# A change to a kernel

A Trainium2 kernel in raw Bass. Each change is traced through the code before it is run; then its result is given, and at the end why.

## The inputs

From the reference program:

~~~python
kernel_name = 'mk_dlrm_tower_d1_rec_r8_3a2b06'
~~~

The reference program's inputs, by name, type and shape:

~~~text
r_dense_features: float32 [512, 128]
ids: int32 [512, 26]
tbl_0: float32 [1000, 128]
tbl_1: float32 [12500, 128]
tbl_2: float32 [1250, 128]
tbl_3: float32 [1000, 128]
tbl_4: float32 [12500, 128]
tbl_5: float32 [1250, 128]
tbl_6: float32 [1000, 128]
tbl_7: float32 [125000, 128]
tbl_8: float32 [12500, 128]
tbl_9: float32 [1250, 128]
tbl_10: float32 [1250, 128]
tbl_11: float32 [1250, 128]
tbl_12: float32 [1250, 128]
tbl_13: float32 [12500, 128]
tbl_14: float32 [1250, 128]
tbl_15: float32 [1250, 128]
tbl_16: float32 [12500, 128]
tbl_17: float32 [12500, 128]
tbl_18: float32 [1000, 128]
tbl_19: float32 [1250, 128]
tbl_20: float32 [12500, 128]
tbl_21: float32 [1000, 128]
tbl_22: float32 [1250, 128]
tbl_23: float32 [12500, 128]
tbl_24: float32 [1000, 128]
tbl_25: float32 [1250, 128]
W_top1: float32 [607, 512]
b_top1: float32 [512]
W_top2: float32 [512, 256]
b_top2: float32 [256]
W_top3: float32 [256, 1]
~~~

## The kernel

This version passes the check below.

~~~python
import numpy as np
import concourse.bass as bass
from concourse import mybir
from contextlib import ExitStack
FP32 = mybir.dt.float32
FP32R = mybir.dt.float32r
BF16 = mybir.dt.bfloat16
INT32 = mybir.dt.int32
UINT32 = mybir.dt.uint32
ACT = mybir.ActivationFunctionType
ALU = mybir.AluOpType
P = 128
B = 512
D = 128
TABLE_ROWS = [1000, 12500, 1250, 1000, 12500, 1250, 1000, 125000, 12500, 1250, 1250, 1250, 1250,
              12500, 1250, 1250, 12500, 12500, 1000, 1250, 12500, 1000, 1250, 12500, 1000, 1250]
TABLES = len(TABLE_ROWS)
N = TABLES + 1
NPAD = 32
H1, H2 = 512, 256
F1, F2 = H1 // P, H2 // P
PAIRS = N * (N - 1) // 2
TILES = B // P
QUADS = P // NPAD
LOOKUP_FROM = [0, 0, 0, 0, 0, 0, 1, 1, 2]
LOOKUPS = len(LOOKUP_FROM)
EARLY_LOOKUPS = LOOKUP_FROM.count(0)
BY_SIZE = sorted(range(TABLES), key=lambda f: TABLE_ROWS[f])
LOOKED_UP = BY_SIZE[:LOOKUPS]
GATHERED = sorted(BY_SIZE[LOOKUPS:])
SLOT_FEATURES = [f + 1 for f in LOOKED_UP] + [0] + [f + 1 for f in GATHERED]
DENSE_SLOT = LOOKUPS
FILL = 4
HALF = (N - 1) // 2
VECS = HALF + 1
VEC_SLOTS = -(-VECS // QUADS)
def gathered_slots(tile):
    return range(sum(first <= tile for first in LOOKUP_FROM), N)
def turn_fills(tile):
    slots = gathered_slots(tile)
    n = -(-len(slots) // FILL)
    return [range(max(slots.start, N - FILL * (n - k)), N - FILL * (n - k - 1)) for k in range(n)]
GATHERS = [(tile, slot) for tile in range(TILES) for slot in gathered_slots(tile) if slot != DENSE_SLOT]
GROUPS = P // QUADS
BANK = 512
GRAM_BANKS = 3
TURN_BANKS = 3
ROUND_GROUPS = 16
ROUNDS = GROUPS // ROUND_GROUPS
CHUNKS = [-(-TABLE_ROWS[f] // P) for f in LOOKED_UP]
CHUNKS_MAX = max(CHUNKS)
CHUNK_BASE = [sum(CHUNKS[:u]) for u in range(LOOKUPS + 1)]
TABLE_BUFS = 3
ONEHOT_MAX = max(n * (B - first * P) for n, first in zip(CHUNKS, LOOKUP_FROM))
WARM_UPS = 18
KEEP_WARM = 4
ACT_QUADS = 1
ACT_CHUNKS = 1
def dve_chunks(u):
    n = CHUNKS[u] - ACT_CHUNKS
    return [range(0, n // 2), range(n // 2, n)]
def chunk_rows(u, c):
    full = CHUNKS[u] - 1
    return P if c < full else TABLE_ROWS[LOOKED_UP[u]] - full * P
def chunk_row_ids():
    p = np.arange(P)
    columns = [p * (CHUNKS[u] - 1) + c if c < CHUNKS[u] - 1 else p + P * c
               for u in range(LOOKUPS) for c in range(CHUNKS[u])]
    return np.stack(columns, axis=1).astype(np.float32)
def pair_row(a, b):
    a, b = min(a, b), max(a, b)
    return D + a * N - a * (a + 1) // 2 + (b - a - 1)
def interaction_rows():
    rows = np.full((P, VEC_SLOTS), D + PAIRS + D)
    for t in range(VECS):
        for m in range(N):
            n = t if t < HALF and t < m <= t + HALF else t + HALF
            if m != n and m != t and (t < HALF or m < HALF):
                rows[(t % QUADS) * NPAD + m, t // QUADS] = pair_row(SLOT_FEATURES[n], SLOT_FEATURES[m])
    return rows
def schedule():
    steps = []
    def prepare(u):
        if u < LOOKUPS:
            steps.append(("prepare", u))
    def lookup(u):
        if u < LOOKUPS:
            steps.append(("lookup", u))
    def turns(tile, first, last):
        steps.extend(("turn", tile, k) for k in range(len(turn_fills(tile)))[first:last])
    def warm():
        steps.append(("warm", sum(kind == "gram" for kind, *_ in steps)))
    early = EARLY_LOOKUPS
    prepare(0)
    prepare(1)
    for k in range(max(early, len(turn_fills(0)))):
        if k < early:
            lookup(k)
            if k + 2 < early:
                prepare(k + 2)
        turns(0, k, k + 1)
        if k == early - 2:
            prepare(early)
    warm()
    steps.append(("gram", 0, 0))
    turns(1, 0, 1)
    steps.append(("gram", 0, 1))
    turns(1, 1, 2)
    steps.append(("last_place", 0))
    prepare(early + 1)
    lookup(early)
    turns(1, 2, 4)
    lookup(early + 1)
    turns(1, 4, None)
    prepare(early + 2)
    for tile in range(1, TILES - 1):
        warm()
        steps.append(("gram", tile, 0))
        turns(tile + 1, 0, 1)
        steps += [("layer1", tile - 1), ("relu1", tile - 1)]
        turns(tile + 1, 1, 2)
        steps += [("gram", tile, 1), ("last_place", tile), ("layer2", tile - 1)]
        if tile == 1:
            lookup(early + 2)
        turns(tile + 1, 2, 3)
        steps.append(("relu2", tile - 1))
        if tile == TILES - 2:
            steps += [("layer1", tile), ("relu1", tile)]
        turns(tile + 1, 3, None)
        steps += [("layer3", tile - 1), ("copy_y", tile - 1)]
    tile = TILES - 1
    warm()
    steps += [("gram", tile, 0), ("gram", tile, 1), ("layer2", tile - 1), ("last_place", tile),
              ("relu2", tile - 1), ("layer1", tile), ("relu1", tile), ("layer3", tile - 1), ("copy_y", tile - 1),
              ("layer2", tile), ("relu2", tile), ("layer3", tile), ("copy_y", tile)]
    return steps
def dlrm_tower(nc, dense, ids, lookup_ids, row_ids, tables, w1_pairs, w1_dense, w2, w3, b1, b2,
               ident, low_mask, out):
    ctx = ExitStack()
    with ctx:
        def sb(name, shape, dt=FP32):
            return ctx.enter_context(nc.sbuf_tensor(name, shape, dt))
        def pb(name, shape):
            return ctx.enter_context(nc.psum_tensor(name, shape, FP32))
        def sem(name):
            return ctx.enter_context(nc.semaphore(name))
        ids_sb = sb("ids_sb", [P, TILES, TABLES], INT32)
        dense_sb = sb("dense_sb", [P, TILES, D])
        rows_sb = sb("rows_sb", [P, len(GATHERS), D])
        table_sb = sb("table_sb", [P, TABLE_BUFS, CHUNKS_MAX, D])
        lookup_ids_sb = sb("lookup_ids_sb", [P, TABLE_BUFS, B], INT32)
        high_sb = sb("high_sb", [P, 2, CHUNKS_MAX, D], FP32R)
        low_sb = sb("low_sb", [P, 2, CHUNKS_MAX, D], FP32R)
        row_ids_sb = sb("row_ids_sb", [P, CHUNK_BASE[LOOKUPS]])
        onehot_sb = sb("onehot_sb", [P, 2, ONEHOT_MAX], FP32R)
        zeros_sb = sb("zeros_sb", [P, BANK], BF16)
        ident_sb = sb("ident_sb", [P, P])
        mask_sb = sb("mask_sb", [P, HALF], INT32)
        w1p_sb = sb("w1p_sb", [P, VEC_SLOTS, H1])
        w1d_sb = sb("w1d_sb", [P, 2, H1])
        w2_sb = sb("w2_sb", [P, F1, H2])
        w3_sb = sb("w3_sb", [P, F2])
        b1_sb = sb("b1_sb", [P, F1])
        b2_sb = sb("b2_sb", [P, F2])
        feats = sb("feats", [P, B, NPAD])
        vecs = sb("vecs", [P, 2, VECS, GROUPS])
        pairs = sb("pairs", [P, VEC_SLOTS, 2, P])
        h1_sb = sb("h1_sb", [P, F1, P])
        h2_sb = sb("h2_sb", [P, F2, P])
        y_sb = table_sb[0:1, 0, 0:B // D, :].rearrange("p c d -> p (c d)")
        turn_ps = [pb(f"turn_ps{i}", [P, FILL, P]) for i in range(TURN_BANKS)]
        gram_ps = [pb(f"gram_ps{i}", [P, BANK]) for i in range(GRAM_BANKS)]
        h1_ps = pb("h1_ps", [P, F1, P])
        tail_ps = pb("tail_ps", [P, BANK])
        h2_ps = tail_ps[:, 0:H2].rearrange("p (f b) -> p f b", f=F2)
        y_ps = tail_ps[0:1, H2:H2 + P]
        def h1_bank(tile, f):
            return turn_ps[0][:, 0, :] if (tile, f) == (TILES - 1, F1 - 1) else h1_ps[:, f, :]
        def h2_bank(tile, c):
            return turn_ps[1][:, 0, :] if (tile, c) == (TILES - 1, F2 - 1) else h2_ps[:, c, :]
        ids_loaded = sem("ids_loaded")
        ident_loaded = sem("ident_loaded")
        dense_loaded = sem("dense_loaded")
        mask_loaded = sem("mask_loaded")
        row_ids_loaded = sem("row_ids_loaded")
        lookup_ids_loaded = [sem(f"lookup_ids_loaded{u}") for u in range(LOOKUPS)]
        table_loaded = [[sem(f"table_loaded{u}_{part}") for part in range(2)] for u in range(LOOKUPS)]
        w1p_loaded = sem("w1p_loaded")
        w1d_loaded = sem("w1d_loaded")
        w2_loaded = sem("w2_loaded")
        small_loaded = sem("small_loaded")
        rows_gathered = [[sem(f"rows_gathered{t}_{k}") for k in range(len(turn_fills(t)))]
                         for t in range(TILES)]
        high_split = sem("high_split")
        low_split = sem("low_split")
        distance_made = sem("distance_made")
        onehot_dve = sem("onehot_dve")
        onehot_act = sem("onehot_act")
        chunk_used = sem("chunk_used")
        slots_zeroed = sem("slots_zeroed")
        zeros_made = sem("zeros_made")
        w1d_summed = sem("w1d_summed")
        turned = sem("turned")
        copied_act = sem("copied_act")
        copied_dve = sem("copied_dve")
        gram_done = sem("gram_done")
        high_taken = sem("high_taken")
        low_taken = sem("low_taken")
        placed_act = sem("placed_act")
        placed_dve = sem("placed_dve")
        h1_done = sem("h1_done")
        h1_relu = sem("h1_relu")
        h2_done = sem("h2_done")
        h2_relu = sem("h2_relu")
        y_done = sem("y_done")
        y_copied = sem("y_copied")
        y_stored = sem("y_stored")
        def onehots(u, chunks):
            rows = B - LOOKUP_FROM[u] * P
            at = onehot_sb[:, u % 2, chunks[0] * rows:(chunks[-1] + 1) * rows]
            return at.rearrange("p (c b) -> p c b", b=rows)
        steps = schedule()
        fills = [step for step in steps if step[0] in ("lookup", "turn")]
        def copier(step):
            if step[0] == "lookup" or step[1] == 0:
                return "act"
            return "act" if step[2] % 2 else "dve"
        copied = {"act": copied_act, "dve": copied_dve}
        def copies(i, engine):
            return sum(copier(step) == engine for step in fills[:i])
        def wait_copied(engine, i):
            for name, copied_by in copied.items():
                if copies(i, name):
                    engine.wait_ge(copied_by, copies(i, name))
        def run(own):
            for kind, *args in steps:
                if kind in own:
                    own[kind](*args)
        def wait_filled(engine, i):
            if fills[i][0] == "lookup":
                engine.wait_ge(chunk_used, CHUNK_BASE[fills[i][1] + 1])
            else:
                engine.wait_ge(turned, sum(kind == "turn" for kind, *_ in fills[:i + 1]))
        block = ctx.enter_context(nc.Block())
        @block.sync
        def _(sp):
            def load_lookup(u):
                at, table, full = u % TABLE_BUFS, tables[LOOKED_UP[u]], CHUNKS[u] - 1
                if u >= TABLE_BUFS:
                    sp.wait_ge(onehot_act, ACT_CHUNKS * (u - TABLE_BUFS + 1))
                    sp.wait_ge(onehot_dve, 2 * (u - TABLE_BUFS + 1))
                    sp.wait_ge(low_split, 2 * (u - TABLE_BUFS + 1))
                sp.dma_start(lookup_ids_sb[:, at, :], lookup_ids[u:u + 1, :].to_broadcast([P, B])).then_inc(
                    lookup_ids_loaded[u], 16)
                by_chunk = table[0:full * P, :].rearrange("(p c) d -> p c d", c=full)
                for part, c in enumerate(dve_chunks(u)):
                    sp.dma_start(table_sb[:, at, c.start:c.stop, :],
                                 by_chunk[:, c.start:c.stop, :]).then_inc(table_loaded[u][part], 16)
                sp.dma_start(table_sb[0:chunk_rows(u, full), at, full, :],
                             table[full * P:, :]).then_inc(table_loaded[u][1], 16)
            sp.dma_start(ids_sb[:, :, :], ids).then_inc(ids_loaded, 16)
            sp.dma_start(row_ids_sb[:, :], row_ids).then_inc(row_ids_loaded, 16)
            load_lookup(0)
            sp.dma_start(ident_sb[:, :], ident).then_inc(ident_loaded, 16)
            sp.dma_start(dense_sb[:, :, :], dense).then_inc(dense_loaded, 16)
            for u in range(1, TABLE_BUFS):
                load_lookup(u)
            sp.dma_start(mask_sb[:, :], low_mask).then_inc(mask_loaded, 16)
            sp.dma_start(w1d_sb[:, :, :], w1_dense).then_inc(w1d_loaded, 16)
            sp.dma_start(b1_sb[:, :], b1).then_inc(small_loaded, 16)
            sp.dma_start(b2_sb[:, :], b2).then_inc(small_loaded, 16)
            sp.dma_start(w3_sb[:, :], w3).then_inc(small_loaded, 16)
            for u in range(TABLE_BUFS, LOOKUPS):
                load_lookup(u)
            sp.dma_start(w1p_sb[:, :, :], w1_pairs).then_inc(w1p_loaded, 16)
            sp.dma_start(w2_sb[:, :, :], w2).then_inc(w2_loaded, 16)
            sp.wait_ge(y_copied, TILES)
            sp.dma_start(out, y_sb[:, :]).then_inc(y_stored, 16)
            sp.wait_ge(y_stored, 16)
        @block.gpsimd
        def _(pool):
            pool.wait_ge(ids_loaded, 16)
            for tile in range(TILES):
                for k, slots in enumerate(turn_fills(tile)):
                    for slot in slots:
                        if slot != DENSE_SLOT:
                            f = SLOT_FEATURES[slot] - 1
                            pool.indirect_dma_start(
                                out=rows_sb[:, GATHERS.index((tile, slot)), :], out_offset=None, in_=tables[f],
                                in_offset=bass.IndirectOffsetOnAxis(
                                    ids_sb[:, tile, f:f + 1].bitcast(UINT32), 0),
                            ).then_inc(rows_gathered[tile][k], 16)
        @block.tensor
        def _(pe):
            def next_bank(step):
                i = fills.index(step)
                if i >= TURN_BANKS:
                    engine = copier(fills[i - TURN_BANKS])
                    pe.wait_ge(copied[engine], copies(i - TURN_BANKS + 1, engine))
                return turn_ps[i % TURN_BANKS]
            def turn(tile, k):
                bank, slots = next_bank(("turn", tile, k)), turn_fills(tile)[k]
                if tile == 0 and k == 0:
                    pe.wait_ge(ident_loaded, 16)
                    pe.wait_ge(dense_loaded, 16)
                if gathers := sum(slot != DENSE_SLOT for slot in slots):
                    pe.wait_ge(rows_gathered[tile][k], 16 * gathers)
                for n, slot in enumerate(slots):
                    rows = dense_sb[:, tile, :] if slot == DENSE_SLOT else rows_sb[:, GATHERS.index((tile, slot)), :]
                    last = nc.tensor.transpose(bank[:, n, :], rows, ident_sb[:, :])
                last.then_inc(turned, 1)
            def lookup(u):
                cols = slice(LOOKUP_FROM[u] * P, B)
                bank = next_bank(("lookup", u))[:, :, :].rearrange("p n b -> p (n b)")[:, cols]
                for c in range(CHUNKS[u]):
                    for part, chunks in enumerate(dve_chunks(u)):
                        if c == chunks[0]:
                            pe.wait_ge(high_split, 2 * u + part + 1)
                            pe.wait_ge(low_split, 2 * u + part + 1)
                            pe.wait_ge(onehot_dve, 2 * u + part + 1)
                    if c >= CHUNKS[u] - ACT_CHUNKS:
                        pe.wait_ge(onehot_act, ACT_CHUNKS * (u + 1) - (CHUNKS[u] - 1 - c))
                    rows = chunk_rows(u, c)
                    picked = onehots(u, [c])[0:rows, 0, :]
                    nc.tensor.matmul(bank, high_sb[0:rows, u % 2, c, :], picked, start=c == 0, stop=False)
                    nc.tensor.matmul(bank, low_sb[0:rows, u % 2, c, :], picked,
                                     start=False, stop=c == CHUNKS[u] - 1).then_inc(chunk_used, 1)
            def gram_round(tile, r):
                i = tile * ROUNDS + r
                if i == 0:
                    pe.wait_ge(slots_zeroed, 1)
                if r == 0:
                    needed = [("lookup", u) for u in range(LOOKUPS) if LOOKUP_FROM[u] <= tile]
                    needed += [("turn", tile, k) for k in range(len(turn_fills(tile)))]
                    wait_copied(pe, 1 + max(fills.index(step) for step in needed))
                if i >= GRAM_BANKS:
                    pe.wait_ge(low_taken, i - GRAM_BANKS + 1)
                for n in range(ROUND_GROUPS):
                    for q in range(QUADS):
                        b = tile * P + q * GROUPS + r * ROUND_GROUPS + n
                        last = nc.tensor.matmul(
                            gram_ps[i % GRAM_BANKS][q * NPAD:(q + 1) * NPAD, n * N:(n + 1) * N],
                            feats[:, b, :], feats[:, b, 0:N], start=True, stop=True)
                last.then_inc(gram_done, 1)
            def layer1(tile):
                cols = slice(tile * P, (tile + 1) * P)
                if tile == 0:
                    pe.wait_ge(w1p_loaded, 16)
                    pe.wait_ge(w1d_summed, 1)
                else:
                    pe.wait_ge(h1_relu, F1 * tile)
                pe.wait_ge(placed_dve, (tile + 1) * ROUNDS)
                pe.wait_ge(placed_act, (tile + 1) * ROUNDS)
                for f in range(F1):
                    fs = slice(f * P, (f + 1) * P)
                    nc.tensor.matmul(h1_bank(tile, f), w1d_sb[:, 0, fs], feats[:, cols, DENSE_SLOT],
                                     start=True, stop=False)
                    for s in range(VEC_SLOTS):
                        k = min(QUADS, VECS - s * QUADS) * NPAD
                        last = nc.tensor.matmul(h1_bank(tile, f), w1p_sb[0:k, s, fs], pairs[0:k, s, tile % 2, :],
                                                start=False, stop=s == VEC_SLOTS - 1)
                    if f >= F1 - 2:
                        last.then_inc(h1_done, 1)
            def layer2(tile):
                if tile == 0:
                    pe.wait_ge(w2_loaded, 16)
                else:
                    pe.wait_ge(h2_relu, F2 * tile)
                    pe.wait_ge(y_copied, tile)
                for c in range(F2):
                    for f in range(F1):
                        if c == 0:
                            pe.wait_ge(h1_relu, F1 * tile + f + 1)
                        last = nc.tensor.matmul(h2_bank(tile, c), w2_sb[:, f, c * P:(c + 1) * P], h1_sb[:, f, :],
                                                start=f == 0, stop=f == F1 - 1)
                    last.then_inc(h2_done, 1)
            def layer3(tile):
                if tile == 0:
                    pe.wait_ge(small_loaded, 48)
                for c in range(F2):
                    pe.wait_ge(h2_relu, F2 * tile + (c + 1 if tile == TILES - 1 else F2))
                    last = nc.tensor.matmul(y_ps, w3_sb[:, c:c + 1], h2_sb[:, c, :],
                                            start=c == 0, stop=c == F2 - 1)
                last.then_inc(y_done, 1)
            def warm(rounds):
                if rounds >= GRAM_BANKS:
                    pe.wait_ge(low_taken, rounds - GRAM_BANKS + 1)
                for _ in range(KEEP_WARM):
                    nc.tensor.matmul(gram_ps[rounds % GRAM_BANKS][:, :], zeros_sb[:, 0:P], zeros_sb[:, :],
                                     start=True, stop=True)
            pe.wait_ge(zeros_made, 1)
            for _ in range(WARM_UPS):
                nc.tensor.matmul(gram_ps[0][:, :], zeros_sb[:, 0:P], zeros_sb[:, :], start=True, stop=True)
            run({"lookup": lookup, "turn": turn, "gram": gram_round, "warm": warm,
                 "layer1": layer1, "layer2": layer2, "layer3": layer3})
        def copy_fill(copy, i):
            kind, which, *k = fills[i]
            if kind == "lookup":
                cols = slice(LOOKUP_FROM[which] * P, B)
                return copy(feats[:, cols, which], turn_ps[i % TURN_BANKS][:, :, :].rearrange("p n b -> p (n b)")[:, cols])
            slots = turn_fills(which)[k[0]]
            return copy(feats[:, which * P:(which + 1) * P, slots.start:slots.stop].rearrange("p b n -> p n b"),
                        turn_ps[i % TURN_BANKS][:, 0:len(slots), :])
        def gram_columns(tile, r, first, count):
            at = gram_ps[(tile * ROUNDS + r) % GRAM_BANKS][:, 0:ROUND_GROUPS * N].rearrange("p (g c) -> p g c", c=N)
            return at[:, :, first:first + count]
        def vec_places(tile, r, last):
            return vecs[:, tile % 2, 0:last, r * ROUND_GROUPS:(r + 1) * ROUND_GROUPS].rearrange("p t g -> p g t")
        def place(engine, copy, placed, tile, r, quads):
            engine.wait_ge(low_taken, tile * ROUNDS + r + 1)
            if r == 0 and tile >= 2:
                engine.wait_ge(h1_done, 2 * (tile - 1))
            first, end = r * ROUND_GROUPS, (r + 1) * ROUND_GROUPS
            for to in quads:
                slots = len(range(to, VECS, QUADS))
                for q in range(QUADS):
                    b = q * GROUPS
                    last = copy(pairs[to * NPAD:(to + 1) * NPAD, 0:slots, tile % 2, b + first:b + end],
                                vecs[q * NPAD:(q + 1) * NPAD, tile % 2, to:VECS:QUADS, first:end])
            last.then_inc(placed, 1)
        @block.scalar
        def _(act):
            def copy_out(*step):
                if copier(step) == "act":
                    i = fills.index(step)
                    wait_filled(act, i)
                    copy_fill(nc.scalar.copy, i).then_inc(copied_act, 1)
            def prepare(u):
                at, full, rest = u % TABLE_BUFS, CHUNKS[u] - 1, chunk_rows(u, CHUNKS[u] - 1)
                cols = slice(LOOKUP_FROM[u] * P, B)
                if u >= 2:
                    act.wait_ge(chunk_used, CHUNK_BASE[u - 1])
                for part, c in enumerate(dve_chunks(u)):
                    act.wait_ge(table_loaded[u][part], 16 * (part + 1))
                    last = nc.scalar.copy(high_sb[:, u % 2, c.start:c.stop, :], table_sb[:, at, c.start:c.stop, :])
                    if part == 1:
                        last = nc.scalar.copy(high_sb[0:rest, u % 2, full, :], table_sb[0:rest, at, full, :])
                    last.then_inc(high_split, 1)
                if u == 0:
                    act.wait_ge(row_ids_loaded, 16)
                act.wait_ge(lookup_ids_loaded[u], 16)
                chunks = range(CHUNKS[u] - ACT_CHUNKS, CHUNKS[u])
                for c in chunks:
                    row = CHUNK_BASE[u] + c
                    nc.scalar.activation(onehots(u, [c])[:, 0, :], lookup_ids_sb[:, at, cols], ACT.Abs,
                                         bias=row_ids_sb[:, row:row + 1], scale=-1.0).then_inc(distance_made, 1)
                for s, c in enumerate(chunks):
                    act.wait_ge(distance_made, u * ACT_CHUNKS + s + 1)
                    picked = onehots(u, [c])[:, 0, :]
                    nc.scalar.activation(picked, picked.bitcast(FP32), ACT.Relu,
                                         bias=1.0, scale=-1.0).then_inc(onehot_act, 1)
            def take_high(tile, r):
                i = tile * ROUNDS + r
                act.wait_ge(gram_done, i + 1)
                if r == 0 and tile >= 2:
                    act.wait_ge(placed_dve, (tile - 1) * ROUNDS)
                nc.scalar.copy(vec_places(tile, r, VECS), gram_columns(tile, r, HALF, VECS)).then_inc(high_taken, 1)
                if r > 0:
                    place_part(tile, r - 1)
            def place_part(tile, r):
                place(act, nc.scalar.copy, placed_act, tile, r, range(QUADS - ACT_QUADS, QUADS))
            def copy_y(tile):
                act.wait_ge(y_done, tile + 1)
                if tile == 0:
                    act.wait_ge(low_split, 2 * LOOKUPS)
                nc.scalar.copy(y_sb[:, tile * P:(tile + 1) * P], y_ps).then_inc(y_copied, 1)
            run({"prepare": prepare, "lookup": lambda u: copy_out("lookup", u),
                 "turn": lambda tile, k: copy_out("turn", tile, k), "gram": take_high,
                 "last_place": lambda tile: place_part(tile, ROUNDS - 1), "copy_y": copy_y})
        @block.vector
        def _(dve):
            def copy_out(*step):
                if copier(step) == "dve":
                    i = fills.index(step)
                    wait_filled(dve, i)
                    copy_fill(nc.vector.tensor_copy, i).then_inc(copied_dve, 1)
            def prepare(u):
                at, full, rest = u % TABLE_BUFS, CHUNKS[u] - 1, chunk_rows(u, CHUNKS[u] - 1)
                cols = slice(LOOKUP_FROM[u] * P, B)
                if u >= 2:
                    dve.wait_ge(chunk_used, CHUNK_BASE[u - 1])
                dve.wait_ge(lookup_ids_loaded[u], 16)
                for part, chunks in enumerate(dve_chunks(u)):
                    for c in chunks:
                        row = CHUNK_BASE[u] + c
                        last = nc.vector.tensor_scalar(onehots(u, [c])[:, 0, :], lookup_ids_sb[:, at, cols],
                                                       row_ids_sb[:, row:row + 1], None, ALU.is_equal)
                    last.then_inc(onehot_dve, 1)
                    dve.wait_ge(high_split, 2 * u + part + 1)
                    first, end = chunks.start, chunks.stop
                    last = nc.vector.tensor_tensor(low_sb[:, u % 2, first:end, :], table_sb[:, at, first:end, :],
                                                   high_sb[:, u % 2, first:end, :].bitcast(FP32), ALU.subtract)
                    if part == 1:
                        last = nc.vector.tensor_tensor(low_sb[0:rest, u % 2, full, :], table_sb[0:rest, at, full, :],
                                                       high_sb[0:rest, u % 2, full, :].bitcast(FP32), ALU.subtract)
                    last.then_inc(low_split, 1)
            def take_low(tile, r):
                i = tile * ROUNDS + r
                if i == 0:
                    dve.wait_ge(w1d_loaded, 16)
                    nc.vector.tensor_tensor(w1d_sb[:, 0, :], w1d_sb[:, 0, :], w1d_sb[:, 1, :],
                                            ALU.add).then_inc(w1d_summed, 1)
                    dve.wait_ge(mask_loaded, 16)
                dve.wait_ge(high_taken, i + 1)
                where = mask_sb[:, :].unsqueeze(1).to_broadcast([P, ROUND_GROUPS, HALF])
                nc.vector.copy_predicated(vec_places(tile, r, HALF), where,
                                          gram_columns(tile, r, 0, HALF)).then_inc(low_taken, 1)
                place(dve, nc.vector.tensor_copy, placed_dve, tile, r, range(QUADS - ACT_QUADS))
            def relu1(tile):
                if tile == 0:
                    dve.wait_ge(small_loaded, 48)
                else:
                    dve.wait_ge(h2_done, F2 * tile)
                for f in range(F1):
                    if f == 0:
                        dve.wait_ge(h1_done, 2 * tile + (1 if tile == TILES - 1 else 2))
                    elif f == F1 - 1:
                        dve.wait_ge(h1_done, 2 * tile + 2)
                    nc.vector.tensor_scalar(h1_sb[:, f, :], h1_bank(tile, f), b1_sb[:, f:f + 1], 0.0,
                                            ALU.add, ALU.max).then_inc(h1_relu, 1)
            def relu2(tile):
                if tile > 0:
                    dve.wait_ge(y_done, tile)
                for c in range(F2):
                    dve.wait_ge(h2_done, F2 * tile + (c + 1 if tile == TILES - 1 else F2))
                    nc.vector.tensor_scalar(h2_sb[:, c, :], h2_bank(tile, c), b2_sb[:, c:c + 1], 0.0,
                                            ALU.add, ALU.max).then_inc(h2_relu, 1)
            nc.vector.memset(zeros_sb[:, :], 0.0).then_inc(zeros_made, 1)
            nc.vector.memset(feats[:, :, N:NPAD], 0.0).then_inc(slots_zeroed, 1)
            dve.wait_ge(row_ids_loaded, 16)
            run({"prepare": prepare, "lookup": lambda u: copy_out("lookup", u),
                 "turn": lambda tile, k: copy_out("turn", tile, k), "gram": take_low,
                 "relu1": relu1, "relu2": relu2})
def kernel(**inputs):
    import concourse.bacc as bacc
    from concourse.bass_utils import run_bass_kernel_spmd
    host = {name: np.asarray(a) for name, a in inputs.items()}
    w1 = host["W_top1"]
    w1_padded = np.concatenate([w1, np.zeros((1, H1), w1.dtype)])
    m = np.arange(P)[:, None] % NPAD
    t = np.arange(HALF)[None, :]
    split = lambda a, parts: np.ascontiguousarray(a.reshape(parts, P, -1).transpose(1, 0, 2))
    arrays = {
        "dense": split(host["r_dense_features"], TILES),
        "ids": split(host["ids"], TILES),
        "lookup_ids": np.ascontiguousarray(host["ids"][:, LOOKED_UP].T),
        "row_ids": chunk_row_ids(),
        "w1_pairs": w1_padded[interaction_rows()],
        "w1_dense": np.ascontiguousarray(np.stack([w1[:D], w1[D + PAIRS:]], axis=1)),
        "w2": split(host["W_top2"], F1),
        "w3": np.ascontiguousarray(host["W_top3"].reshape(F2, P).T),
        "b1": np.ascontiguousarray(host["b_top1"].reshape(F1, P).T),
        "b2": np.ascontiguousarray(host["b_top2"].reshape(F2, P).T),
        "ident": np.eye(P, dtype=np.float32),
        "low_mask": ((m > t) & (m <= t + HALF)).astype(np.int32),
    }
    for f in range(TABLES):
        arrays[f"tbl_{f}"] = np.ascontiguousarray(host[f"tbl_{f}"])
    nc = bacc.Bacc("TRN2", target_bir_lowering=False, num_devices=1)
    aps = {name: nc.dram_tensor(f"in_{name}", a.shape, mybir.dt.from_np(a.dtype), kind="ExternalInput").ap()
           for name, a in arrays.items()}
    out = nc.dram_tensor("y", (1, B), FP32, kind="ExternalOutput").ap()
    tables = [aps.pop(f"tbl_{f}") for f in range(TABLES)]
    dlrm_tower(nc, tables=tables, out=out, **aps)
    result = run_bass_kernel_spmd(nc, [{f"in_{name}": a for name, a in arrays.items()}], core_ids=[0])
    return result.results[0]["y"].reshape(B, 1)
~~~

## The check

Each version is built for the chip and then run in the instruction-level simulator with its race detector on. The run must end, and the outputs must be finite and agree with the reference within bounds. A version can fail by a data race, a semaphore race, a deadlock, NaN or inf, wrong values, a read of memory that it has not written, or a refusal by the build. The simulator fills memory that was never written with NaN and refuses most reads of bytes that still belong to an earlier tile. The race detector takes semaphore waits and drains, with what follows from them, as order. Queue order serves between TensorE's matmuls and transposes, except in the row-tile case below; on another engine it does not order a compute instruction's write after an earlier compute instruction's read, whatever the distance. It also counts as data races, when nothing orders them, two engines on one PSUM bank and 32-partition quadrant, reads included; two matmuls from different row tiles of one tiling mode into one bank and quadrant; and two Pool instructions in which different Q7 cores both read or both write the same 16 partitions, the cores being counted from each operand's start partition. A wait on an engine's compute instruction covers its earlier compute instructions. Most reads of SBUF or PSUM bytes last written under another tensor's name are refused, padding included.

## Change 1, to the kernel above

~~~diff
--- before.py
+++ after.py
@@ -43,7 +43,7 @@
 GATHERS = [(tile, slot) for tile in range(TILES) for slot in gathered_slots(tile) if slot != DENSE_SLOT]
 GROUPS = P // QUADS
 BANK = 512
-GRAM_BANKS = 3
+GRAM_BANKS = 2
 TURN_BANKS = 3
 ROUND_GROUPS = 16
 ROUNDS = GROUPS // ROUND_GROUPS
@@ -54,7 +54,7 @@
 ONEHOT_MAX = max(n * (B - first * P) for n, first in zip(CHUNKS, LOOKUP_FROM))
 WARM_UPS = 18
 KEEP_WARM = 4
-ACT_QUADS = 1
+ACT_ROWS = 2 * NPAD
 ACT_CHUNKS = 1
 def dve_chunks(u):
     n = CHUNKS[u] - ACT_CHUNKS
@@ -106,9 +106,9 @@
     turns(1, 0, 1)
     steps.append(("gram", 0, 1))
     turns(1, 1, 2)
-    steps.append(("last_place", 0))
     prepare(early + 1)
     lookup(early)
+    steps.append(("place", 0))
     turns(1, 2, 4)
     lookup(early + 1)
     turns(1, 4, None)
@@ -119,10 +119,11 @@
         turns(tile + 1, 0, 1)
         steps += [("layer1", tile - 1), ("relu1", tile - 1)]
         turns(tile + 1, 1, 2)
-        steps += [("gram", tile, 1), ("last_place", tile), ("layer2", tile - 1)]
+        steps += [("gram", tile, 1), ("layer2", tile - 1)]
         if tile == 1:
             lookup(early + 2)
         turns(tile + 1, 2, 3)
+        steps.append(("place", tile))
         steps.append(("relu2", tile - 1))
         if tile == TILES - 2:
             steps += [("layer1", tile), ("relu1", tile)]
@@ -130,7 +131,7 @@
         steps += [("layer3", tile - 1), ("copy_y", tile - 1)]
     tile = TILES - 1
     warm()
-    steps += [("gram", tile, 0), ("gram", tile, 1), ("layer2", tile - 1), ("last_place", tile),
+    steps += [("gram", tile, 0), ("gram", tile, 1), ("layer2", tile - 1), ("place", tile),
               ("relu2", tile - 1), ("layer1", tile), ("relu1", tile), ("layer3", tile - 1), ("copy_y", tile - 1),
               ("layer2", tile), ("relu2", tile), ("layer3", tile), ("copy_y", tile)]
     return steps
@@ -171,6 +172,7 @@
         turn_ps = [pb(f"turn_ps{i}", [P, FILL, P]) for i in range(TURN_BANKS)]
         gram_ps = [pb(f"gram_ps{i}", [P, BANK]) for i in range(GRAM_BANKS)]
         h1_ps = pb("h1_ps", [P, F1, P])
+        place_ps = pb("place_ps", [P, VEC_SLOTS, P])
         tail_ps = pb("tail_ps", [P, BANK])
         h2_ps = tail_ps[:, 0:H2].rearrange("p (f b) -> p f b", f=F2)
         y_ps = tail_ps[0:1, H2:H2 + P]
@@ -206,6 +208,7 @@
         gram_done = sem("gram_done")
         high_taken = sem("high_taken")
         low_taken = sem("low_taken")
+        place_done = sem("place_done")
         placed_act = sem("placed_act")
         placed_dve = sem("placed_dve")
         h1_done = sem("h1_done")
@@ -342,6 +345,19 @@
                             gram_ps[i % GRAM_BANKS][q * NPAD:(q + 1) * NPAD, n * N:(n + 1) * N],
                             feats[:, b, :], feats[:, b, 0:N], start=True, stop=True)
                 last.then_inc(gram_done, 1)
+            def place(tile):
+                pe.wait_ge(low_taken, (tile + 1) * ROUNDS)
+                if tile > 0:
+                    pe.wait_ge(placed_dve, tile)
+                    pe.wait_ge(placed_act, tile)
+                for q in range(QUADS):
+                    for to in range(QUADS):
+                        slots = len(range(to, VECS, QUADS))
+                        last = nc.tensor.matmul(
+                            place_ps[to * NPAD:(to + 1) * NPAD, 0:slots, q * GROUPS:(q + 1) * GROUPS],
+                            ident_sb[:, q * NPAD:(q + 1) * NPAD], vecs[:, tile % 2, to:VECS:QUADS, :],
+                            start=True, stop=True, tile_position=(0, to * NPAD))
+                last.then_inc(place_done, 1)
             def layer1(tile):
                 cols = slice(tile * P, (tile + 1) * P)
                 if tile == 0:
@@ -349,8 +365,8 @@
                     pe.wait_ge(w1d_summed, 1)
                 else:
                     pe.wait_ge(h1_relu, F1 * tile)
-                pe.wait_ge(placed_dve, (tile + 1) * ROUNDS)
-                pe.wait_ge(placed_act, (tile + 1) * ROUNDS)
+                pe.wait_ge(placed_dve, tile + 1)
+                pe.wait_ge(placed_act, tile + 1)
                 for f in range(F1):
                     fs = slice(f * P, (f + 1) * P)
                     nc.tensor.matmul(h1_bank(tile, f), w1d_sb[:, 0, fs], feats[:, cols, DENSE_SLOT],
@@ -391,7 +407,7 @@
             pe.wait_ge(zeros_made, 1)
             for _ in range(WARM_UPS):
                 nc.tensor.matmul(gram_ps[0][:, :], zeros_sb[:, 0:P], zeros_sb[:, :], start=True, stop=True)
-            run({"lookup": lookup, "turn": turn, "gram": gram_round, "warm": warm,
+            run({"lookup": lookup, "turn": turn, "gram": gram_round, "warm": warm, "place": place,
                  "layer1": layer1, "layer2": layer2, "layer3": layer3})
         def copy_fill(copy, i):
             kind, which, *k = fills[i]
@@ -406,18 +422,11 @@
             return at[:, :, first:first + count]
         def vec_places(tile, r, last):
             return vecs[:, tile % 2, 0:last, r * ROUND_GROUPS:(r + 1) * ROUND_GROUPS].rearrange("p t g -> p g t")
-        def place(engine, copy, placed, tile, r, quads):
-            engine.wait_ge(low_taken, tile * ROUNDS + r + 1)
-            if r == 0 and tile >= 2:
+        def place_out(engine, copy, placed, tile, rows, slots):
+            engine.wait_ge(place_done, tile + 1)
+            if tile >= 2:
                 engine.wait_ge(h1_done, 2 * (tile - 1))
-            first, end = r * ROUND_GROUPS, (r + 1) * ROUND_GROUPS
-            for to in quads:
-                slots = len(range(to, VECS, QUADS))
-                for q in range(QUADS):
-                    b = q * GROUPS
-                    last = copy(pairs[to * NPAD:(to + 1) * NPAD, 0:slots, tile % 2, b + first:b + end],
-                                vecs[q * NPAD:(q + 1) * NPAD, tile % 2, to:VECS:QUADS, first:end])
-            last.then_inc(placed, 1)
+            copy(pairs[rows, 0:slots, tile % 2, :], place_ps[rows, 0:slots, :]).then_inc(placed, 1)
         @block.scalar
         def _(act):
             def copy_out(*step):
@@ -453,12 +462,10 @@
                 i = tile * ROUNDS + r
                 act.wait_ge(gram_done, i + 1)
                 if r == 0 and tile >= 2:
-                    act.wait_ge(placed_dve, (tile - 1) * ROUNDS)
+                    act.wait_ge(place_done, tile - 1)
                 nc.scalar.copy(vec_places(tile, r, VECS), gram_columns(tile, r, HALF, VECS)).then_inc(high_taken, 1)
-                if r > 0:
-                    place_part(tile, r - 1)
-            def place_part(tile, r):
-                place(act, nc.scalar.copy, placed_act, tile, r, range(QUADS - ACT_QUADS, QUADS))
+            def place_part(tile):
+                place_out(act, nc.scalar.copy, placed_act, tile, slice(0, ACT_ROWS), VEC_SLOTS)
             def copy_y(tile):
                 act.wait_ge(y_done, tile + 1)
                 if tile == 0:
@@ -466,7 +473,7 @@
                 nc.scalar.copy(y_sb[:, tile * P:(tile + 1) * P], y_ps).then_inc(y_copied, 1)
             run({"prepare": prepare, "lookup": lambda u: copy_out("lookup", u),
                  "turn": lambda tile, k: copy_out("turn", tile, k), "gram": take_high,
-                 "last_place": lambda tile: place_part(tile, ROUNDS - 1), "copy_y": copy_y})
+                 "place": place_part, "copy_y": copy_y})
         @block.vector
         def _(dve):
             def copy_out(*step):
@@ -505,7 +512,8 @@
                 where = mask_sb[:, :].unsqueeze(1).to_broadcast([P, ROUND_GROUPS, HALF])
                 nc.vector.copy_predicated(vec_places(tile, r, HALF), where,
                                           gram_columns(tile, r, 0, HALF)).then_inc(low_taken, 1)
-                place(dve, nc.vector.tensor_copy, placed_dve, tile, r, range(QUADS - ACT_QUADS))
+            def place_part(tile):
+                place_out(dve, nc.vector.tensor_copy, placed_dve, tile, slice(ACT_ROWS, P), VEC_SLOTS - 1)
             def relu1(tile):
                 if tile == 0:
                     dve.wait_ge(small_loaded, 48)
@@ -529,7 +537,7 @@
             nc.vector.memset(feats[:, :, N:NPAD], 0.0).then_inc(slots_zeroed, 1)
             dve.wait_ge(row_ids_loaded, 16)
             run({"prepare": prepare, "lookup": lambda u: copy_out("lookup", u),
-                 "turn": lambda tile, k: copy_out("turn", tile, k), "gram": take_low,
+                 "turn": lambda tile, k: copy_out("turn", tile, k), "gram": take_low, "place": place_part,
                  "relu1": relu1, "relu2": relu2})
 def kernel(**inputs):
     import concourse.bacc as bacc
~~~

### Trace

1. Hunks in order.
- `GRAM_BANKS` 3 to 2: one `gram_ps` bank fewer; waits on `low_taken` in `gram_round` and `warm` shift.
- `ACT_QUADS` replaced by `ACT_ROWS` = 64.
- Schedule: `last_place` removed; `place` comes after `lookup(early)` for tile 0, after `turns(tile + 1, 2, 3)` in the loop, after `layer2` for tile 3.
- New `place_ps` [128, 4, 128] fp32, new semaphore `place_done`.
- New TensorE `place`: 16 matmuls per tile, `vecs` to `place_ps`.
- `layer1` waits `placed_*` >= tile+1.
- `place_out`: one copy per engine, `place_ps` to `pairs`.
- `take_high` waits `place_done` >= tile-1. ScalarE takes rows 0:64 with 4 slots, VectorE rows 64:128 with 3.

2. Constants and space. N = 27, HALF = 13, VECS = 14, VEC_SLOTS = 4, GROUPS = 32, ROUNDS = 2. PSUM before: 3 turn + 3 gram + h1 + tail = 8 banks. After: 3 + 2 + h1 + place + tail = 8; `place_ps` is 4·128·4 = 2048 bytes, one bank. SBUF is unchanged.

3. Matmul operands. `slots` for to = 0..3: vecs {0,4,8,12}, {1,5,9,13}, {2,6,10}, {3,7,11}, so 4, 4, 3, 3. Stationary `ident_sb[:, q*32:(q+1)*32]` is K = 128, M = 32, from partition 0. Moving is [128, slots, 32] fp32 in SBUF, 128 or 96 columns. The output starts at partition to·32. The Trainium skill, TensorE: Matmul & The Clock Gate, states that the row position must match the operands' SBUF start partition and the column position the output's start partition; (0, to·32) meets both. All 16 use row 0, so no two row tiles share the bank. The output is strided in runs of 32 fp32 inside one bank; the Trainium skill, PSUM — Partial Sum Buffer, describes strided outputs as setting bits only on addressed columns and as slow when non-contiguous. Each matmul has `start=True, stop=True`: a later start clears bits, not data, and nothing accumulates, so earlier q blocks survive.

4. Values. out[m, s, g] = sum over p of ident[p, q·32+m]·vecs[p, to+4s, g] = vecs[q·32+m, to+4s, g], landing in partition to·32+m, slot s, column q·32+g. The removed copy wrote `pairs[to*32+m, s, q*32+g]` from `vecs[q*32+m, to+4s, g]`; the map is identical. The sum spans all 128 partitions, so is any `vecs` element unwritten or NaN? `take_high` writes `vec_places(tile, r, VECS)` on all partitions, t 0:14, g 0:16 then 16:32, from gram columns 13:27. Gram rows 27:32 of each quadrant come from `feats[:, :, N:NPAD]`, memset to 0. All finite, and the zero weights add exact zeros.

5. Unwritten PSUM. Slot 3 is written only for to = 0, 1, partitions 0:64. ScalarE reads rows 0:64 slots 0:4; VectorE reads rows 64:128 slots 0:3. Both stay within written bytes. `layer1` with s = 3 has k = min(4, 14-12)·32 = 64 and reads `pairs[0:64, 3]`, written by ScalarE; s = 0..2 read 128 rows, written by the two copies.

6. Bank conflict on `place_ps`. ScalarE reads quadrants 0-1, VectorE quadrants 2-3: same bank, different quadrants, outside the check's rule. Both wait `place_done` >= tile+1, which hangs on the last matmul; matmuls complete in program order per the PSUM page above. The next `place` waits `placed_dve` and `placed_act` >= tile, one increment per tile each: tile 1 waits 1, tile 3 waits 3.

7. `vecs` read and reuse. `place(tile)` waits `low_taken` >= 2(tile+1): 2, 4, 6, 8. `take_low` itself waits `high_taken` >= i+1, so ScalarE's writes are covered. Overwrite: `take_high(2, 0)` waits `place_done` >= 1 (tile 0 read slot 0), `take_high(3, 0)` waits 2. Round 1 follows that wait on the same queue. VectorE's predicated write waits `high_taken`, which follows it. `ident_sb` was waited for in `turn(0, 0)` on TensorE.

8. `pairs` reuse. `place_out` for tile 2 waits `h1_done` >= 2; `layer1` increments at f = 2, 3, so 2 means layer1(0) finished with slot 0. Tile 3 waits 4, layer1(1). Both engines carry this wait. `layer1(tile)` waits both `placed_*` >= tile+1, final values 4.

9. Two gram banks. Round i writes bank i%2 after `low_taken` >= i-1, that is round i-2 read by VectorE, and by ScalarE through `high_taken`. i = 2 waits 1, i = 7 waits 6. `warm(rounds)` is called with 0, 2, 4, 6: bank 0 each time, waits 1, 3, 5, which are rounds 0, 2, 4, the last users of bank 0. `take_high` and `take_low` on one bank remain ordered by `high_taken`.

10. Removed waits. The old `place` waited `low_taken` on ScalarE and VectorE after each round, and `h1_done` only at r == 0 from tile 2. Did another access lean on them? On VectorE the `h1_done` wait at r == 0 guarded `pairs` only; `relu1` has its own. On ScalarE the `low_taken` wait ordered nothing else: its `vecs` overwrite now follows `place_done`, which follows `low_taken`. Its fill copies write `feats` after `wait_filled`. The last-tile borrowing of `turn_ps[0]` in `layer1(3)` needs the last fills' copies done: `gram_round(3, 0)` runs `wait_copied` on TensorE earlier in the queue.

11. Deadlock. TensorE, ScalarE and VectorE walk the same `steps`; a cycle among them across steps needs a wait on a later step. Order: gram(0,0), turn, gram(0,1), turn, prepare 7, lookup 6, place 0, ..., gram(1,0), layer1(0), relu1(0), gram(1,1), layer2(0), lookup 8, turn, place 1, relu2(0). `layer1(0)` needs place 0, earlier. For tile 2: gram(2,0) needs `place_done` 1; layer1(1) needs place 1; place 2 needs `h1_done` 2 from layer1(0) and `placed` 2; then layer1(2) follows place 2 and relu2(1). Last: gram(3,0), gram(3,1) needing `low_taken` 6 from gram(2,1), layer2(2), place 3 needing `low_taken` 8 and `h1_done` 4, relu2(2), layer1(3). Every wait on another step points to an earlier step. The sync queue's lookup loads wait on prepare steps whose order is unchanged.

12. Semaphores. `place_done` has one incrementer in order; `placed_act` and `placed_dve` one engine each, so each wait value names a single instruction.

13. Weighing. No certain fault was found. The builder's handling of `tile_position` and of the strided three-dimensional output is not printed. The riskiest new access is the pair of concurrent reads of the one `place_ps` bank, closed by `slice(0, ACT_ROWS)` against `slice(ACT_ROWS, P)` with `VEC_SLOTS - 1`, and by the `placed_*` waits in `place`. The forecast is a pass, with a build refusal of the new matmul as the main remaining risk.

Verdict before the run: it passes the check (chance of passing: 80 in 100).

### Result

The version passed the check. It also gave the right result on a Trainium2 chip.

## Why change 1 passed

A near version failed with a data race:

~~~text
PsumBankConflict: PSUM bank conflict (core 0): Activation READ(place_ps) and the earlier DVE READ(place_ps) both use PSUM bank 6, partitions 0-31, and nothing orders them: the earlier instruction is DVE instruction #92 and engine Activation is only synchronized with DVE instructions through #78.
Prior Instruction I-1789 : DVE TensorCopy out=[dt.float32@pairs_set+768:[[1024, 64], [1, 128]]] in=[dt.float32@place_ps_set+384:[[512, 64], [1, 128]]]  update:S[placed_dve]++1
Current Instruction I-1603 : ACT TensorCopy wait:S[place_done]>=1 out=[dt.float32@pairs_set:[[1024, 128], [256, 2], [1, 128]]] in=[dt.float32@place_ps_set:[[512, 128], [1, 256]]]  update:S[placed_act]++1
~~~

From that version to this one:

~~~diff
--- before.py
+++ after.py
@@ -55,5 +55,5 @@
 WARM_UPS = 18
 KEEP_WARM = 4
-ACT_SLOTS = 2
+ACT_ROWS = 2 * NPAD
 ACT_CHUNKS = 1
 def dve_chunks(u):
@@ -423,15 +423,9 @@
         def vec_places(tile, r, last):
             return vecs[:, tile % 2, 0:last, r * ROUND_GROUPS:(r + 1) * ROUND_GROUPS].rearrange("p t g -> p g t")
-        def place_out(engine, copy, placed, tile, slots):
+        def place_out(engine, copy, placed, tile, rows, slots):
             engine.wait_ge(place_done, tile + 1)
             if tile >= 2:
                 engine.wait_ge(h1_done, 2 * (tile - 1))
-            whole = [s for s in slots if (s + 1) * QUADS <= VECS]
-            last = copy(pairs[:, whole[0]:whole[-1] + 1, tile % 2, :], place_ps[:, whole[0]:whole[-1] + 1, :])
-            for s in slots:
-                if s not in whole:
-                    k = (VECS - s * QUADS) * NPAD
-                    last = copy(pairs[0:k, s, tile % 2, :], place_ps[0:k, s, :])
-            last.then_inc(placed, 1)
+            copy(pairs[rows, 0:slots, tile % 2, :], place_ps[rows, 0:slots, :]).then_inc(placed, 1)
         @block.scalar
         def _(act):
@@ -472,5 +466,5 @@
                 nc.scalar.copy(vec_places(tile, r, VECS), gram_columns(tile, r, HALF, VECS)).then_inc(high_taken, 1)
             def place_part(tile):
-                place_out(act, nc.scalar.copy, placed_act, tile, range(ACT_SLOTS))
+                place_out(act, nc.scalar.copy, placed_act, tile, slice(0, ACT_ROWS), VEC_SLOTS)
             def copy_y(tile):
                 act.wait_ge(y_done, tile + 1)
@@ -520,5 +514,5 @@
                                           gram_columns(tile, r, 0, HALF)).then_inc(low_taken, 1)
             def place_part(tile):
-                place_out(dve, nc.vector.tensor_copy, placed_dve, tile, range(ACT_SLOTS, VEC_SLOTS))
+                place_out(dve, nc.vector.tensor_copy, placed_dve, tile, slice(ACT_ROWS, P), VEC_SLOTS - 1)
             def relu1(tile):
                 if tile == 0:
~~~

The weakest place is the pair of copies out of `place_ps`. ScalarE and VectorE both wait only on `place_done` (and `h1_done` from tile 2), so nothing orders one against the other, and `place_ps` is one 2048-byte bank. The deciding rule comes from the check's list and from the Trainium skill, PSUM — Partial Sum Buffer: two engines on one bank and 32-partition quadrant collide, reads included and even at disjoint columns, while different quadrants run clean. `slice(0, ACT_ROWS)` gives ScalarE partitions 0-63 and `slice(ACT_ROWS, P)` gives VectorE 64-127.

The near version split by slot. With `range(ACT_SLOTS)`, I-1603 reads slots 0-1 over 128 partitions (`[[512, 128], [1, 256]]`). With `range(ACT_SLOTS, VEC_SLOTS)`, the partial copy `place_ps[0:k, s, :]` becomes I-1789: slot 3 at offset 384, k = 64 partitions. The columns differ, but both touch partitions 0-31 of bank 6, which the message names; message and skill page agree.

The row split also fits the data. Slot 3 is written only for to = 0, 1, so `VEC_SLOTS` for ScalarE and `VEC_SLOTS - 1` for VectorE keep both reads on written bytes; reading 4 slots on VectorE was not run.

The trace in hindsight. The forecast was right. Step 6 decided it: the two readers of `place_ps` sit in quadrants 0-1 and 2-3, which removes the exact hazard that the near version's message reports. Step 5 closed the unwritten slot 3.

Step 10 holds one false statement: "On ScalarE the `low_taken` wait ordered nothing else". That wait also placed ScalarE's next `take_high` read of a gram bank after VectorE's last read of it. The order survives through `gram_done`, since `gram_round` waits `low_taken` >= i-1 before rewriting the bank.

Step 13 left the builder's handling of `tile_position` and of the strided output open; the pass and the right result on the chip settle both.

To carry over. When a change splits the evacuation of one PSUM bank between ScalarE and VectorE with no wait between them, check that their partition ranges fall in different 32-partition quadrants; a split by columns still conflicts. Then check each range against the slots that the matmuls wrote there.
